# A change to a kernel

A Trainium2 kernel in Tile for eight cores. Each change is traced through the code before it is run; then its result is given, and at the end why.

## The inputs

From the reference program:

~~~python
kernel_name = 'mk_adj_resnorm_d1_adj_1024_4cbaf3'
_drawn_inputs = setup_float32
def setup_float32(seed: int = 0):
    np.random.seed(seed)
    _w = jnp.asarray
    def _rec_inputs():
        import jax
        import jax.numpy as jnp
        _gk = jax.random.key(0)
        x = -0.0002928 + 1 * jax.random.normal(jax.random.fold_in(_gk, 1), (4096, 1024), jnp.float32)
        _w = (1.0 + jnp.arange(4096, dtype=jnp.float32)) ** -0.5
        _w = _w / _w.mean()
        _pij = jnp.clip(0.0078125 * _w[:, None] * _w[None, :], 0.0, 1.0)
        _a = jax.random.uniform(jax.random.fold_in(_gk, 2), (4096, 4096)) < _pij
        _af = _a.astype(jnp.float32)
        adj = _af
        return x, adj
    x, adj = _rec_inputs()
    def _L0_gnn_setup():
        import jax, jax.numpy as jnp
        import numpy as np
        N = 4096
        D_IN = 1024
        H = 16
        DH = D_IN // H
        ALPHA = 0.2
        MASK_VAL = -65500.0
        key = jax.random.key(0)
        ks = jax.random.split(key, 7)
        x = jax.random.normal(ks[0], (N, D_IN), dtype=jnp.float32)
        adj = jax.random.randint(ks[1], (N, N), 0, 2).astype(jnp.float32)
        s = 1.0 / np.sqrt(D_IN)
        W_seq = jax.random.normal(ks[2], (D_IN, D_IN), dtype=jnp.float32) * s
        a1 = jax.random.normal(ks[3], (DH,), dtype=jnp.float32) / np.sqrt(DH)
        a2 = jax.random.normal(ks[4], (DH,), dtype=jnp.float32) / np.sqrt(DH)
        W_out = jax.random.normal(ks[5], (D_IN, D_IN), dtype=jnp.float32) * s
        b_out = jax.random.normal(ks[6], (D_IN,), dtype=jnp.float32) * 0.01
        return {'x': x, 'adj': adj, 'W_seq': W_seq, 'a1': a1, 'a2': a2, 'W_out': W_out, 'b_out': b_out}
    _L0_gnn_all = _L0_gnn_setup()
    _L0_gnn_in = {k: v for k, v in _L0_gnn_all.items() if k in ('W_seq', 'a1', 'a2', 'W_out', 'b_out', )}
    del _L0_gnn_all
    return {
        "x": x,
        "adj": adj,
        "L0_gnn_W_seq": _L0_gnn_in["W_seq"],
        "L0_gnn_a1": _L0_gnn_in["a1"],
        "L0_gnn_a2": _L0_gnn_in["a2"],
        "L0_gnn_W_out": _L0_gnn_in["W_out"],
        "L0_gnn_b_out": _L0_gnn_in["b_out"],
    }
def setup_float32(seed=0):
    import zlib
    import numpy as np
    out = dict(_drawn_inputs(seed))
    spreads = {}
    factors = {'L0_gnn_b_out': 6.155}
    for name, (base, spread) in spreads.items():
        noise = np.random.default_rng([zlib.crc32(name.encode()), seed]).standard_normal(out[name].shape)
        drawn = base * np.exp(spread * noise) if base else spread * noise
        out[name] = jnp.asarray(drawn.astype(out[name].dtype))
    for name, factor in factors.items():
        out[name] = (out[name] * factor).astype(out[name].dtype)
    return out
def setup_inputs():
    return {k: jnp.asarray(v).astype(jnp.bfloat16) for k, v in setup_float32(0).items()}
~~~

## The kernel

This version passes the check below.

~~~python
from contextlib import ExitStack
from concourse import bass, mybir
from concourse import replica_groups as RG
from concourse.libnrt import PhysicalAddress, get_dma_mask_from_physical
from concourse.masks import make_identity
A = mybir.ActivationFunctionType
O = mybir.AluOpType
AX = mybir.AxisListType
BF = mybir.dt.bfloat16
F32 = mybir.dt.float32
P = 128
H = 16
DH = 64
E1 = 65
NG = 4
HG = H // NG
VW = HG * E1
GW = 4 * (VW + HG) + 2 * (VW + HG) + 2
SCORE_LIMIT = 30.0
DEN_LIMIT = 1e-3
def input_shard_spec():
    return {"adj": (("core_a", "core_b", "hbm"), None)}
def kernel(tc, ins, outs):
    nc = tc.nc
    x, adj = ins["x"], ins["adj"]
    wseq, wout = ins["L0_gnn_W_seq"], ins["L0_gnn_W_out"]
    a1, a2, bout = ins["L0_gnn_a1"], ins["L0_gnn_a2"], ins["L0_gnn_b_out"]
    out = outs[0]
    groups = [list(range(8))]
    es = ExitStack()
    with es:
        keep = es.enter_context(tc.sbuf_pool(name="keep", bufs=1))
        ident = keep.tile([P, P], BF, name="ident")
        make_identity(nc, ident[:])
        ones = keep.tile([1, P], BF, name="ones")
        mh = keep.tile([P, 1], F32, name="mh")
        nc.vector.memset(mh[:], -0.5)
        chk = keep.tile([P, 16], F32, name="chk")
        flag = keep.tile([1, 1], mybir.dt.int32, name="flag")
        bo = keep.tile([1, 1024], BF, name="bo")
        R16 = keep.tile([P, 4, H], BF, name="R16")
        sk = keep.tile([P, 4, H, 2], F32, name="sk")
        Bf = keep.tile([P, 4, H], F32, name="Bf")
        Bp = keep.tile([P, 2, H], F32, name="Bp")
        abd = keep.tile([P, 2, 2], BF, name="abd")
        Wa = keep.tile([P, NG, 8, 16], BF, name="Wa")
        hidT = keep.tile([P, 8, 512], BF, name="hidT")
        adjD = keep.tile([P, 4, 5, 512], BF, name="adjD")
        adjX = keep.tile([P, 4, 3, 512], BF, name="adjX")
        An = keep.tile([P, 4, 4, 3, P], BF, name="An")
        Vs = [keep.tile([P, 8, GW], BF, name=f"V{g}") for g in range(NG)]
        Vf = [v[:].rearrange("p r f -> p (r f)") for v in Vs]
        W = Vf[3][:, 0:8192].rearrange("p (g k c) -> p g k c", g=NG, k=8)
        stg = [Vf[3][:, 8192:10752]] + [Vf[2][:, i * 2560:(i + 1) * 2560] for i in range(3)]
        stg = [v.rearrange("p (t j c) -> p t j c", t=4, j=5) for v in stg]
        xs = Vf[2][:, 7680:11776].rearrange("p (t c) -> p t c", t=4)
        rpool = es.enter_context(tc.sbuf_pool(name="rpool", bufs=3))
        body = ExitStack()
        prem = body.enter_context(tc.sbuf_pool(name="prem", bufs=1))
        work = body.enter_context(tc.sbuf_pool(name="work", bufs=4, reuse_waits="tile"))
        xw = body.enter_context(tc.sbuf_pool(name="xw", bufs=6, reuse_waits="tile"))
        small = body.enter_context(tc.sbuf_pool(name="small", bufs=2))
        psA = body.enter_context(tc.psum_pool(name="psA", bufs=2, reuse_waits="tile"))
        psX = body.enter_context(tc.psum_pool(name="psX", bufs=6, reuse_waits="tile"))
        def bank():
            px = psX.tile([P, 512], F32, name="px")
            return px[:]
        def bbank():
            return bank().bitcast(BF).rearrange("p (k c) -> p k c", k=8)
        nc.vector.memset(ones[:], 1.0)
        def vviews(g):
            full = Vs[g][:]
            V = full[:, :, 0:4 * VW].rearrange("p r (t h e) -> p r t h e", t=4, e=E1)
            o = 4 * VW
            C = full[:, :, o:o + 4 * HG].rearrange("p r (t h) -> p r t h", t=4)
            o += 4 * HG
            nC = full[:, :, o:o + 2 * HG].rearrange("p r (t h) -> p r t h", t=2)
            o += 2 * HG
            Vp = full[:, :, o:o + 2 * VW].rearrange("p r (t h e) -> p r t h e", t=2, e=E1)
            return V, C, nC, Vp
        def make_R(h):
            pr = bank()
            for t in range(4):
                nc.tensor.matmul(pr[:, t * P:(t + 1) * P], R16[:, t, h:h + 1].broadcast_to([P, P]), ident[:], start=True, stop=True)
            rb = rpool.tile([P, 512], BF, name="rb")
            nc.scalar.copy(rb[:], pr[:])
            return rb
        with body:
            xT = hidT
            adjDf = adjD[:].rearrange("p q j i -> p (q j i)")
            xsf = Vf[2][:, 7680:11776]
            WT = [v.rearrange("p (c k) -> p c k", c=2) for v in (adjDf[:, 7680:9728], xsf[:, 0:2048], xsf[:, 2048:4096], xsf[:, 0:2048])]
            wv = wseq.rearrange("(k p) c -> p k c", p=P)
            nc.vector.memset(abd[:], 0.0)
            pid = nc.sync.partition_id()
            nc.scalar.dma_start(out=W[:, 0], in_=wv[:, :, 0:256])
            for w, aw in ((0, a1), (1, a2)):
                for hh in range(2):
                    nc.scalar.dma_start(out=abd[hh * DH:(hh + 1) * DH, hh, w:w + 1], in_=aw[:, None])
            for t in range(0, 4, 2):
                nc.sync.dma_start(out=xs[:, t:t + 2, :], in_=x[bass.ds(pid * 512 + t * P, 2 * P), :].rearrange("(t p) c -> p t c", p=P))
            adv = adj.rearrange("(t p) (q c) -> p t q c", p=P, q=4)
            def load_adj(q, after=None):
                st = stg[q]
                for dst, lo, hi in ((An[:, :, q, 0:2, :].rearrange("p t j c -> p t (j c)"), 0, 256),
                                    (st[:, :, 0:2, :].rearrange("p t j c -> p t (j c)"), 256, 512),
                                    (An[:, :, q, 2, :], 512, 640),
                                    (st[:, :, 2:5, :].rearrange("p t j c -> p t (j c)"), 640, 1024)):
                    d = nc.sync.dma_start(out=dst, in_=adv[:, :, q, lo:hi])
                    if after is not None:
                        tc.add_manual_dep(d.ins, after.ins.name, mybir.DependencyInfo(mybir.DependencyClass.Sync, mybir.DependencyReason.DATA), reason="bulk load behind the first exchange")
            for q in range(2):
                load_adj(q)
            nc.sync.dma_start(out=W[:, 1], in_=wv[:, :, 256:512])
            flip = [1]
            def pcopy(dst, src):
                flip[0] ^= 1
                if flip[0]:
                    nc.scalar.copy(dst, src)
                else:
                    nc.vector.tensor_copy(dst, src)
            def W_T(g):
                for c2 in range(2):
                    pt = bbank()
                    for k in range(8):
                        nc.tensor.transpose(pt[:, k, :], W[:, g, k, c2 * P:(c2 + 1) * P], ident[:])
                    pcopy(WT[g][:, c2, :].rearrange("p (k j) -> p k j", k=8), pt)
            def W_a(g):
                psw = bank()[:, 0:64].rearrange("p (k c j) -> p k c j", k=8, c=2)
                for c2 in range(2):
                    for k in range(8):
                        nc.tensor.matmul(psw[:, k, c2, :], WT[g][:, c2, k * P:(k + 1) * P], abd[:].rearrange("p a b -> p (a b)"), start=True, stop=True)
                pw = psw.rearrange("p k c j -> p k (c j)")
                nc.vector.tensor_copy(Wa[:, g, :, 0:8], pw)
                nc.vector.tensor_tensor(Wa[:, g, :, 8:16], pw, Wa[:, g, :, 0:8], op=O.subtract)
            def scores(g):
                pssc = bank()[:, 0:64].rearrange("p (t c) -> p t c", t=4)
                for t in range(4):
                    for k in range(8):
                        nc.tensor.matmul(pssc[:, t], xT[:, k, t * P:(t + 1) * P], Wa[:, g, k, :], start=(k == 0), stop=(k == 7))
                hs = slice(g * HG, (g + 1) * HG)
                lo = small.tile([P, 4, 8], F32, name="lo")
                nc.scalar.copy(lo[:], pssc[:, :, 8:16])
                nc.vector.tensor_tensor(sk[:, :, hs, :].rearrange("p t h w -> p t (h w)"), pssc[:, :, 0:8], lo[:], op=O.add)
                s1v = sk[:, :, hs, 0]
                s2v = sk[:, :, hs, 1]
                mine = prem.tile([P, GW], BF, name=f"mine{g}")
                Vm = mine[:, 0:4 * VW].rearrange("p (t h e) -> p t h e", t=4, e=E1)
                o = 4 * VW
                Cm = mine[:, o:o + 4 * HG].rearrange("p (t h) -> p t h", t=4)
                o += 4 * HG
                nCm = mine[:, o:o + 2 * HG].rearrange("p (t h) -> p t h", t=2)
                o += 2 * HG
                Vp = mine[:, o:o + 2 * VW].rearrange("p (t h e) -> p t h e", t=2, e=E1)
                nc.scalar.activation(Bf[:, :, hs], s2v, A.Exp)
                nc.scalar.activation(Bp[:, :, hs], s2v[:, 0:2], A.Exp, scale=0.2)
                nc.scalar.activation(Cm, s2v, A.Exp, scale=-0.8)
                nc.scalar.copy(Vm[:, :, :, DH], Bf[:, :, hs])
                nc.scalar.copy(Vp[:, :, :, DH], Bp[:, :, hs])
                nc.gpsimd.tensor_scalar(nCm, Cm[:, 0:2, :], -1.0, None, op0=O.mult)
                nc.scalar.activation(R16[:, :, hs], s1v, A.Exp, scale=0.8)
                nc.gpsimd.memset(mine[:, GW - 2:GW], 0.0)
                if g == NG - 1:
                    sq = small.tile([P, 2, 4 * H], F32, name="sq")
                    nc.vector.tensor_tensor(sq[:].rearrange("p w n -> p n w"), sk[:].rearrange("p t h w -> p (t h) w"), sk[:].rearrange("p t h w -> p (t h) w"), op=O.mult)
                    nc.vector.tensor_reduce(out=mine[:, GW - 2:GW - 1], in_=sq[:, 1, :], op=O.max, axis=AX.X)
                    nc.vector.tensor_reduce(out=chk[:, 8:9], in_=sq[:, 0, :], op=O.max, axis=AX.X)
                return mine, Vm, Vp, hs
            W_T(0)
            for t in range(4):
                pt = bbank()
                for k in range(8):
                    nc.tensor.transpose(pt[:, k, :], xs[:, t, k * P:(k + 1) * P], ident[:])
                pcopy(xT[:, :, t * P:(t + 1) * P], pt)
                if t == 2:
                    W_a(0)
            def adjT(q):
                st = stg[q]
                for dst, src, n in ((adjD[:, q, 0:2], st[:, :, 0:2, :], 2), (adjD[:, q, 2:4], st[:, :, 2:4, :], 2),
                                    (adjD[:, q, 4:5], st[:, :, 4:5, :], 1), (adjX[:, q, 0:2], An[:, :, q, 0:2, :], 2),
                                    (adjX[:, q, 2:3], An[:, :, q, 2:3, :], 1)):
                    pt = bbank().rearrange("p (a t) c -> p a t c", a=2)
                    for jj in range(n):
                        for t in range(4):
                            nc.tensor.transpose(pt[:, jj, t, :], src[:, t, jj, :], ident[:])
                    pcopy(dst.rearrange("p a (t i) -> p a t i", t=4), pt[:, 0:n])
            rbs = {}
            last = [None]
            def seqV(g):
                mine, Vm, Vp, hs = scores(g)
                for th in range(2):
                    ps = bank().rearrange("p (t h e) -> p t h e", t=2, e=DH)
                    for t2 in range(2):
                        t = th * 2 + t2
                        for k in range(8):
                            nc.tensor.matmul(
                                ps[:, t2].rearrange("p h e -> p (h e)"), xT[:, k, t * P:(t + 1) * P],
                                W[:, g, k, :], start=(k == 0), stop=(k == 7))
                    tsl = slice(th * 2, th * 2 + 2)
                    last[0] = nc.vector.tensor_tensor(
                        Vm[:, tsl, :, 0:DH], ps, Bf[:, tsl, hs, None].broadcast_to([P, 2, HG, DH]), op=O.mult)
                    if th == 0:
                        nc.vector.tensor_tensor(
                            Vp[:, :, :, 0:DH], ps, Bp[:, :, hs, None].broadcast_to([P, 2, HG, DH]), op=O.mult)
                return mine
            def send(cc, i, g, mine):
                return cc.remote_dma_broadcast_einops(Vs[g][:], mine[:], remote_sem=cc.sems[i], repeat="R p f -> S p R f")
            hids = [None]
            hd = {}
            DJ = ((1, 2, 3), (1, 3, 4), (0, 2, 0), (0, 3, 1), (1, 1, 2))
            XJ = ((0, 0), (0, 1), (1, 0))
            def start_head(h):
                rb = rbs[h] if h in rbs else make_R(h)
                dg = work.tile([P, 4, P], BF, name="dg")
                nc.vector.tensor_tensor(dg[:], rb[:].rearrange("p (t i) -> p t i", t=4), ident[:, None, :].broadcast_to([P, 4, P]), op=O.mult)
                hd[h] = {"rb": rb, "dg": dg, "n": 0, "late": [], "acc": None}
            def stage_a(h, q):
                g, hh = divmod(h, HG)
                V, C, nC, Vp = vviews(g)
                d = hd[h]
                rb, dg = d["rb"], d["dg"]
                xt = []
                for xi, (dr, t) in enumerate(XJ):
                    rm = bank()
                    for ib in range(4):
                        nc.tensor.matmul(rm[:, ib * P:(ib + 1) * P], An[:, ib, q, xi, :], dg[:, ib, :], start=True, stop=True)
                    Tx = xw.tile([P, 512], BF, name="Tx")
                    nc.scalar.activation(Tx[:], rm, A.Relu, bias=nC[:, 2 * q + dr, t, hh:hh + 1])
                    xt.append(Tx)
                T = work.tile([P, 5, 512], BF, name="T")
                for dr, t, s in DJ:
                    nc.vector.tensor_scalar(T[:, s, :], rb[:], C[:, 2 * q + dr, t, hh:hh + 1], None, op0=O.max)
                    if s == 4:
                        nc.gpsimd.tensor_tensor(T[:, 3:5], T[:, 3:5], adjD[:, q, 3:5], op=O.mult)
                nc.vector.tensor_tensor(T[:, 0:3], T[:, 0:3], adjD[:, q, 0:3], op=O.mult)
                d[q] = (xt, T)
            def stage_b(h, q):
                g, hh = divmod(h, HG)
                V, C, nC, Vp = vviews(g)
                d = hd[h]
                xt, T = d.pop(q)
                if d["acc"] is None:
                    d["acc"] = psA.tile([P, 4, E1], F32, name="acc")
                acc = d["acc"]
                def mm(stat, mov):
                    for ib in range(4):
                        n = d["n"]
                        d["n"] += 1
                        nc.tensor.matmul(acc[:, ib, :], stat[:, ib * P:(ib + 1) * P], mov, start=(n == 0), stop=(n == 175))
                for xi, (dr, t) in enumerate(XJ):
                    mm(adjX[:, q, xi, :], Vp[:, 2 * q + dr, t, hh, :])
                for a in d["late"]:
                    mm(*a)
                for xi, (dr, t) in enumerate(XJ):
                    mm(xt[xi][:], V[:, 2 * q + dr, t, hh, :])
                for dr, t, s in DJ[2:]:
                    mm(T[:, s, :], V[:, 2 * q + dr, t, hh, :])
                d["late"] = [(T[:, s, :], V[:, 2 * q + dr, t, hh, :]) for dr, t, s in DJ[0:2]]
                if q == 3 or (h < 2 and q == 1):
                    for a in d["late"]:
                        mm(*a)
                    d["late"] = []
            def finish_head(h):
                acc = hd.pop(h)["acc"]
                rec = work.tile([P, 4], F32, name="rec")
                nc.vector.reciprocal(rec[:], acc[:, :, DH])
                if h == 0:
                    nc.vector.tensor_scalar(chk[:, 9:13], rec[:], SCORE_LIMIT ** 2 * DEN_LIMIT, None, op0=O.mult)
                if h % 2 == 0:
                    hids[0] = work.tile([P, 4, 2, DH], BF, name="hid")
                hid = hids[0]
                for ib in range(4):
                    nc.scalar.activation(hid[:, ib, h % 2, :], acc[:, ib, 0:DH], A.Copy, scale=rec[:, ib:ib + 1])
            def pair_T(h):
                hid = hids[0]
                ph = bbank()
                for ib in range(4):
                    nc.tensor.transpose(ph[:, ib, :], hid[:, ib].rearrange("p a e -> p (a e)"), ident[:])
                nc.scalar.copy(hidT[:, h // 2, :], ph[:, 0:4].rearrange("p t i -> p (t i)"))
            with tc.collective(replica_groups=groups, shared_outs=[Vs[0][:]], sems=1) as cc:
                i0 = send(cc, 0, 0, seqV(0))
                cc.wait_inc(cc.sems[0], i0, acquire=[Vs[0][:]])
            for q in range(2, 4):
                load_adj(q, last[0])
            for g in (2, 3):
                d = nc.sync.dma_start(out=W[:, g], in_=wv[:, :, g * 256:(g + 1) * 256])
                tc.add_manual_dep(d.ins, last[0].ins.name, mybir.DependencyInfo(mybir.DependencyClass.Sync, mybir.DependencyReason.DATA), reason="bulk load behind the first exchange")
            adjT(0)
            rbs[0] = make_R(0)
            W_T(1)
            adjT(1)
            W_a(1)
            m1 = seqV(1)
            with tc.collective(replica_groups=groups, shared_outs=[Vs[1][:]], sems=1) as cc:
                i0 = send(cc, 0, 1, m1)
                cc.wait_inc(cc.sems[0], i0, acquire=[Vs[1][:]])
            wo = Vf[0][:, 0:8192].rearrange("p (k c) -> p k c", k=8)
            xs2 = Vf[0][:, 8192:12288].rearrange("p (t c) -> p t c", t=4)
            def load_tail():
                nc.sync.dma_start(out=bo[:], in_=bout[None, :])
                nc.sync.dma_start(out=wo, in_=wout.rearrange("(k p) c -> p k c", p=P))
                nc.sync.dma_start(out=xs2, in_=x[bass.ds(pid * 512, 512), :].rearrange("(t p) c -> p t c", p=P))
            def raise_flag():
                nc.vector.tensor_copy(chk[:, 0:8], Vs[NG - 1][:, :, GW - 2])
                c1 = small.tile([P, 1], F32, name="c1")
                cb = small.tile([P, 1], BF, name="cb")
                nc.vector.tensor_reduce(out=c1[:], in_=chk[:, 0:13], op=O.max, axis=AX.X)
                nc.vector.tensor_scalar(cb[:], c1[:], 1.0 / SCORE_LIMIT ** 2, 1e4, op0=O.mult, op1=O.min)
                pf = bank()
                nc.tensor.matmul(pf[0:1, 0:P], cb[:], ident[:], start=True, stop=True)
                fm = small.tile([1, 1], F32, name="fm")
                nc.vector.tensor_reduce(out=fm[:], in_=pf[0:1, 0:P], op=O.max, axis=AX.X)
                nc.vector.tensor_scalar(flag[:], fm[:], 1.0, None, op0=O.is_gt)
            def exact_attention():
                S2D = nc.dram_tensor("gat_s2", [H, 4096], F32).ap()
                SQD = nc.dram_tensor("gat_seq", [4096, 1024], BF).ap()
                S2b = Vf[1][:, 0:8192].bitcast(F32)
                arow = Vf[1][:, 8192:12288]
                Wf = Vf[2][:, 0:8192].rearrange("p (k c) -> p k c", k=8)
                uu = Vf[2][:, 0:8192].bitcast(F32)
                Pm = Vf[2][:, 8192:12288]
                madj = Vf[3][:, 0:8192].bitcast(F32)
                PT = Vf[3][:, 8192:12288].rearrange("p (j i) -> p j i", j=32)
                dflat = adjD[:].rearrange("p q j i -> p (q j i)")
                seqh = dflat[:, 0:2048].rearrange("p (j e) -> p j e", j=32)
                hidf = dflat[:, 2048:6144].rearrange("p (t c) -> p t c", t=4)
                xj = dflat[:, 6144:7168]
                xTj = dflat[:, 7168:8192].rearrange("p (k n) -> p k n", k=8)
                sqb = dflat[:, 8192:9216]
                xflat = adjX[:].rearrange("p q j i -> p (q j i)")
                tmp = xflat[:, 0:2048].bitcast(F32)
                av2 = xflat[:, 2048:2048 + DH]
                s2c = xflat[:, 2112:2144].bitcast(F32)
                nc.sync.dma_start(out=Wf, in_=wseq.rearrange("(k p) c -> p k c", p=P))
                nc.sync.dma_start(out=av2, in_=a2[None, :].broadcast_to([P, DH]))
                for jb in range(32):
                    rows = slice(jb * P, (jb + 1) * P)
                    nc.sync.dma_start(out=xj, in_=x[rows, :])
                    pt = bbank()
                    for k in range(8):
                        nc.tensor.transpose(pt[:, k, :], xj[:, k * P:(k + 1) * P], ident[:])
                    nc.vector.tensor_copy(xTj, pt)
                    for c in range(2):
                        cs = slice(c * 512, (c + 1) * 512)
                        ps = bank()
                        for k in range(8):
                            nc.tensor.matmul(ps, xTj[:, k, :], Wf[:, k, cs], start=(k == 0), stop=(k == 7))
                        nc.scalar.copy(sqb[:, cs], ps)
                        nc.vector.tensor_tensor(tmp[:, cs].rearrange("p (h e) -> p h e", e=DH), ps.rearrange("p (h e) -> p h e", e=DH), av2[:, None, :].broadcast_to([P, 8, DH]), op=O.mult)
                        nc.vector.tensor_reduce(out=s2c[:, c * 8:(c + 1) * 8], in_=tmp[:, cs].rearrange("p (h e) -> p h e", e=DH), op=O.add, axis=AX.X)
                    nc.sync.dma_start(out=SQD[rows, :], in_=sqb)
                    with nc.allow_non_contiguous_dma(reason="scores are stored transposed"):
                        nc.sync.dma_start(out=S2D[:, rows].rearrange("h j -> j h"), in_=s2c)
                sqv = SQD.rearrange("(j p) (h e) -> p j h e", p=P, e=DH)
                for ib in range(4):
                    nc.sync.dma_start(out=arow, in_=adj[ib * P:(ib + 1) * P, :])
                    nc.vector.tensor_scalar(madj, arow, -1.0, 65500.0, op0=O.add, op1=O.mult)
                    for h in range(H):
                        nc.sync.dma_start(out=S2b, in_=S2D[h:h + 1, :].broadcast_to([P, 4096]))
                        nc.sync.dma_start(out=seqh, in_=sqv[:, :, h, :])
                        nc.vector.tensor_scalar(uu, S2b, sk[:, ib, h, 0:1], None, op0=O.add)
                        nc.vector.scalar_tensor_tensor(uu, uu, 0.2, uu, op0=O.mult, op1=O.max)
                        nc.vector.tensor_tensor(uu, uu, madj, op=O.add)
                        mx = small.tile([P, 1], F32, name="mx")
                        dn = small.tile([P, 1], F32, name="dn")
                        nc.vector.tensor_reduce(out=mx[:], in_=uu, op=O.max, axis=AX.X)
                        nc.vector.tensor_scalar(mx[:], mx[:], -1.0, None, op0=O.mult)
                        nc.scalar.activation(Pm, uu, A.Exp, bias=mx[:], accum_out=dn[:])
                        nc.vector.reciprocal(dn[:], dn[:])
                        for j8 in range(4):
                            pt = bbank()
                            for j in range(8):
                                nc.tensor.transpose(pt[:, j, :], Pm[:, (j8 * 8 + j) * P:(j8 * 8 + j + 1) * P], ident[:])
                            nc.vector.tensor_copy(PT[:, j8 * 8:(j8 + 1) * 8, :], pt)
                        pa = bank()[:, 0:DH]
                        for j in range(32):
                            nc.tensor.matmul(pa, PT[:, j, :], seqh[:, j, :], start=(j == 0), stop=(j == 31))
                        nc.scalar.activation(hidf[:, ib, h * DH:(h + 1) * DH], pa, A.Copy, scale=dn[:])
                    pt = bbank()
                    for k in range(8):
                        nc.tensor.transpose(pt[:, k, :], hidf[:, ib, k * P:(k + 1) * P], ident[:])
                    nc.vector.tensor_copy(hidT[:, :, ib * P:(ib + 1) * P], pt)
                for po, cs in zip(pos0, CS):
                    nc.tensor.matmul(po, ones[:], bo[:, cs], start=True, stop=False)
                    po_mm(po, 0, cs, range(8))
            steps = [(0, 0), (0, 1), (1, 0), (1, 1), (0, 2), (0, 3), (1, 2), (1, 3)]
            steps += [(h, q) for h in range(2, H) for q in range(4)]
            start_head(0)
            stage_a(0, 0)
            start_head(1)
            ms = {}
            done = []
            for i, (h, q) in enumerate(steps):
                if i + 1 < len(steps):
                    stage_a(*steps[i + 1])
                for hf, at in list(done):
                    if at + 1 == i:
                        finish_head(hf)
                    if at + 3 == i:
                        if hf % 2:
                            pair_T(hf)
                        done.remove((hf, at))
                stage_b(h, q)
                if q == 1 and 0 < h < H - 1:
                    start_head(h + 1)
                if q == 3:
                    done.append((h, i))
                if (h, q) == (4, 1):
                    load_tail()
                if (h, q) == (12, 1):
                    raise_flag()
                if (h, q) == (13, 1):
                    unsafe = nc.values_load(flag[:])
                if i == 1:
                    adjT(2)
                if i == 2:
                    adjT(3)
                if i in (3, 5):
                    g = 2 if i == 3 else 3
                    W_T(g)
                    W_a(g)
                if i in (4, 6):
                    g = 2 if i == 4 else 3
                    ms[g] = seqV(g)
                    if g == 3:
                        with tc.collective(replica_groups=groups, shared_outs=[v[:] for v in Vs[2:4]], sems=2) as cc:
                            i0 = send(cc, 0, 2, ms[2])
                            i1 = send(cc, 1, 3, ms[3])
                            cc.wait_inc(cc.sems[0], i0, acquire=[Vs[2][:]])
                            cc.wait_inc(cc.sems[1], i1, acquire=[Vs[3][:]])
            def po_mm(po, ib, cs, ks):
                for k in ks:
                    nc.tensor.matmul(po, hidT[:, k, ib * P:(ib + 1) * P], wo[:, k, cs], start=False, stop=(k == 7))
            CS = (slice(0, 512), slice(512, 1024))
            pos0 = []
            for cs in CS:
                po = bank()
                nc.tensor.matmul(po, ones[:], bo[:, cs], start=True, stop=False)
                po_mm(po, 0, cs, range(7))
                pos0.append(po)
            acc = hd.pop(H - 1)["acc"]
            rec = work.tile([P, 4], F32, name="rec")
            nc.vector.reciprocal(rec[:], acc[:, :, DH])
            hid = hids[0]
            ph = bbank()
            for ib in range(4):
                hv = hid[:, ib, 1, :]
                if ib % 2:
                    nc.scalar.activation(hv, acc[:, ib, 0:DH], A.Copy, scale=rec[:, ib:ib + 1])
                else:
                    nc.vector.tensor_scalar(hv, acc[:, ib, 0:DH], rec[:, ib:ib + 1], None, op0=O.mult)
            for ib in range(4):
                nc.tensor.transpose(ph[:, ib, :], hid[:, ib].rearrange("p a e -> p (a e)"), ident[:])
                dst = hidT[:, H // 2 - 1, ib * P:(ib + 1) * P]
                if ib % 2:
                    nc.scalar.copy(dst, ph[:, ib, :])
                else:
                    nc.vector.tensor_copy(dst, ph[:, ib, :])
                if ib == 0:
                    for po, cs in zip(pos0, CS):
                        po_mm(po, 0, cs, (7,))
            with tc.If(unsafe, preferred_fallthrough_block=False):
                exact_attention()
            ob = adjX[:].rearrange("p q j i -> p (q j i)")[:, 0:4096].rearrange("p (t c) -> p t c", t=4)
            Gs = [Vf[g][:, 0:8192].rearrange("p (r c) -> p r c", r=8) for g in (1, 2, 3)]
            Gs.append(adjD[:].rearrange("p q j i -> p (q j i)")[:, 0:8192].rearrange("p (r c) -> p r c", r=8))
            z = [Vf[1][:, 8192 + 2048 * i:8192 + 2048 * (i + 1)].bitcast(F32) for i in range(2)]
            u = [Vf[2][:, 8192 + 2048 * i:8192 + 2048 * (i + 1)].bitcast(F32) for i in range(2)]
            ex = [adjX[:].rearrange("p q j i -> p (q j i)")[:, 4096 + 1024 * i:4096 + 1024 * (i + 1)] for i in range(2)]
            ov = out.rearrange("(r t p) c -> p r t c", p=P, t=4)
            cco = body.enter_context(tc.collective(replica_groups=groups, shared_outs=Gs, sems=6))
            for ib in range(4):
                zt = z[ib % 2]
                ut = u[ib % 2]
                et = ex[ib % 2]
                st = small.tile([P, 2, 6], F32, name="st")
                mv_ = small.tile([P, 2], F32, name="mv_")
                rs = small.tile([P, 1], F32, name="rs")
                nm = small.tile([P, 1], F32, name="nm")
                for c in range(2):
                    cs = CS[c]
                    if ib == 0:
                        po = pos0[c]
                    else:
                        po = bank()
                        nc.tensor.matmul(po, ones[:], bo[:, cs], start=True, stop=False)
                        po_mm(po, ib, cs, range(8))
                    nc.scalar.activation(et[:, cs], po, A.Exp)
                    relu_x = nc.vector.scalar_tensor_tensor(ut[:, cs], po, 0.0, xs2[:, ib, cs], op0=O.max, op1=O.add)
                    if ib == 1 and c == 0:
                        tc.add_manual_dep(relu_x.ins, first_done.ins.name, mybir.DependencyInfo(mybir.DependencyClass.NoSync, mybir.DependencyReason.DATA), reason="finish the first block of rows first")
                    nc.vector.scalar_tensor_tensor(zt[:, cs], et[:, cs], 1.0, ut[:, cs], op0=O.min, op1=O.add)
                    nc.vector.bn_stats(out=st[:, c, :], in_=zt[:, cs])
                nc.vector.bn_aggr(out=mv_[:], in_=st[:])
                sd = small.tile([P, 1], F32, name="sd")
                nc.vector.tensor_scalar(sd[:], mv_[:, 1:2], 1e-5, None, op0=O.add)
                nc.gpsimd.tensor_tensor(rs[:], sd[:], mh[:], op=O.pow)
                nc.vector.scalar_tensor_tensor(nm[:], mv_[:, 0:1], -1.0, rs[:], op0=O.mult, op1=O.mult)
                if ib == 0:
                    nc.scalar.activation(ob[:, ib, CS[0]], zt[:, CS[0]], A.Identity, scale=rs[:], bias=nm[:])
                    first_done = nc.vector.tensor_scalar(ob[:, ib, CS[1]], zt[:, CS[1]], rs[:], nm[:], op0=O.mult, op1=O.add)
                else:
                    nc.scalar.activation(ob[:, ib, :], zt[:], A.Identity, scale=rs[:], bias=nm[:])
                pieces = ((2 * ib, CS[0]), (2 * ib + 1, CS[1])) if ib < 2 else ((ib + 2, slice(0, 1024)),)
                for arm in tc.SwitchCoreId([mybir.EngineType.Pool, mybir.EngineType.SP], n=128):
                    rank = arm.logical % 8
                    base = arm.logical - rank
                    tgt = RG.logical_to_physical_core_id(base, arm.node_id_4)
                    pa = PhysicalAddress.from_phys(tgt, node_id=arm.node_id_4)
                    if rank == 0:
                        if ib == 0:
                            cco.wait_entry_barrier(synchronizes=Gs)
                        tot = 0
                        for r in range(1, 8):
                            src = RG.logical_to_physical_core_id(base + r, arm.node_id_4)
                            tot += get_dma_mask_from_physical(src, tgt).bit_count()
                        for si, cs in pieces:
                            cco.wait_inc(cco.sems[si], tot, acquire=[Gs[ib][:, :, cs]])
                        nc.sync.dma_start(out=ov[:, 0, ib, :], in_=ob[:, ib, :])
                        for si, cs in pieces:
                            for r in range(1, 8):
                                nc.sync.dma_start(out=ov[:, r, ib, cs], in_=Gs[ib][:, r, cs])
                    else:
                        mask = get_dma_mask_from_physical(arm.pa.phys, tgt)
                        for si, cs in pieces:
                            cco.remote_dma(Gs[ib][:, rank, cs], ob[:, ib, cs], remote_sem=cco.sems[si], pid=pa.pnc, routing_id=pa.rid, dma_engine_mask=mask)
~~~

## The check

Each version is built for the chip and then run in the instruction-level simulator with its race detector on. The run must end, and the outputs must be finite and agree with the reference within bounds. A version can fail by a data race, a semaphore race, a deadlock, NaN or inf, wrong values, a read of memory that it has not written, or a refusal by the build. The simulator fills memory that was never written with NaN and refuses most reads of bytes that still belong to an earlier tile. Tile gives a tile its slot at its first write; tiles of one tag take their slots in the order in which the code first writes them, while other ready work may be reordered; a deadlock over slots is found when the kernel is built. The race detector takes semaphore waits and drains, with what follows from them, as order. Queue order serves between TensorE's matmuls and transposes, except in the row-tile case below; on another engine it does not order a compute instruction's write after an earlier compute instruction's read, whatever the distance. It also counts as data races, when nothing orders them, two engines on one PSUM bank and 32-partition quadrant, reads included; two matmuls from different row tiles of one tiling mode into one bank and quadrant; and two Pool instructions in which different Q7 cores both read or both write the same 16 partitions, the cores being counted from each operand's start partition. A wait on an engine's compute instruction covers its earlier compute instructions. Most reads of SBUF or PSUM bytes last written under another tensor's name are refused, padding included.

## Change 1, to the kernel above

~~~diff
--- before.py
+++ after.py
@@ -313,7 +313,9 @@
                 nc.vector.tensor_scalar(flag[:], fm[:], 1.0, None, op0=O.is_gt)
             def exact_attention():
                 S2D = nc.dram_tensor("gat_s2", [H, 4096], F32).ap()
+                S1D = nc.dram_tensor("gat_s1", [4, H, P], F32).ap()
                 SQD = nc.dram_tensor("gat_seq", [4096, 1024], BF).ap()
+                HD = nc.dram_tensor("gat_hid", [512, 1024], BF).ap()
                 S2b = Vf[1][:, 0:8192].bitcast(F32)
                 arow = Vf[1][:, 8192:12288]
                 Wf = Vf[2][:, 0:8192].rearrange("p (k c) -> p k c", k=8)
@@ -327,56 +329,67 @@
                 xj = dflat[:, 6144:7168]
                 xTj = dflat[:, 7168:8192].rearrange("p (k n) -> p k n", k=8)
                 sqb = dflat[:, 8192:9216]
+                hh_ = dflat[:, 9216:9216 + DH]
                 xflat = adjX[:].rearrange("p q j i -> p (q j i)")
                 tmp = xflat[:, 0:2048].bitcast(F32)
                 av2 = xflat[:, 2048:2048 + DH]
                 s2c = xflat[:, 2112:2144].bitcast(F32)
+                s1c = xflat[:, 2144:2146].bitcast(F32)
+                mx = xflat[:, 2146:2148].bitcast(F32)
+                dn = xflat[:, 2148:2150].bitcast(F32)
+                fb = [bank() for _ in range(3)]
+                fbt = [v.bitcast(BF).rearrange("p (k c) -> p k c", k=8) for v in fb]
                 nc.sync.dma_start(out=Wf, in_=wseq.rearrange("(k p) c -> p k c", p=P))
                 nc.sync.dma_start(out=av2, in_=a2[None, :].broadcast_to([P, DH]))
-                for jb in range(32):
-                    rows = slice(jb * P, (jb + 1) * P)
-                    nc.sync.dma_start(out=xj, in_=x[rows, :])
-                    pt = bbank()
+                with nc.allow_non_contiguous_dma(reason="scores are stored transposed"):
+                    for t in range(4):
+                        nc.sync.dma_start(out=S1D[t].rearrange("h p -> p h"), in_=sk[:, t, :, 0])
+                with tc.For_i(0, 32) as jb:
+                    nc.sync.dma_start(out=xj, in_=x[bass.ds(jb * P, P), :])
+                    pt = fbt[0]
                     for k in range(8):
                         nc.tensor.transpose(pt[:, k, :], xj[:, k * P:(k + 1) * P], ident[:])
                     nc.vector.tensor_copy(xTj, pt)
                     for c in range(2):
                         cs = slice(c * 512, (c + 1) * 512)
-                        ps = bank()
+                        ps = fb[1 + c]
                         for k in range(8):
                             nc.tensor.matmul(ps, xTj[:, k, :], Wf[:, k, cs], start=(k == 0), stop=(k == 7))
                         nc.scalar.copy(sqb[:, cs], ps)
                         nc.vector.tensor_tensor(tmp[:, cs].rearrange("p (h e) -> p h e", e=DH), ps.rearrange("p (h e) -> p h e", e=DH), av2[:, None, :].broadcast_to([P, 8, DH]), op=O.mult)
                         nc.vector.tensor_reduce(out=s2c[:, c * 8:(c + 1) * 8], in_=tmp[:, cs].rearrange("p (h e) -> p h e", e=DH), op=O.add, axis=AX.X)
-                    nc.sync.dma_start(out=SQD[rows, :], in_=sqb)
+                    nc.sync.dma_start(out=SQD[bass.ds(jb * P, P), :], in_=sqb)
                     with nc.allow_non_contiguous_dma(reason="scores are stored transposed"):
-                        nc.sync.dma_start(out=S2D[:, rows].rearrange("h j -> j h"), in_=s2c)
+                        nc.sync.dma_start(out=S2D[:, bass.ds(jb * P, P)].rearrange("h j -> j h"), in_=s2c)
                 sqv = SQD.rearrange("(j p) (h e) -> p j h e", p=P, e=DH)
-                for ib in range(4):
-                    nc.sync.dma_start(out=arow, in_=adj[ib * P:(ib + 1) * P, :])
+                with tc.For_i(0, 4) as ib:
+                    nc.sync.dma_start(out=arow, in_=adj[bass.ds(ib * P, P), :])
                     nc.vector.tensor_scalar(madj, arow, -1.0, 65500.0, op0=O.add, op1=O.mult)
-                    for h in range(H):
-                        nc.sync.dma_start(out=S2b, in_=S2D[h:h + 1, :].broadcast_to([P, 4096]))
-                        nc.sync.dma_start(out=seqh, in_=sqv[:, :, h, :])
-                        nc.vector.tensor_scalar(uu, S2b, sk[:, ib, h, 0:1], None, op0=O.add)
+                    with tc.For_i(0, H) as h:
+                        nc.sync.dma_start(out=S2b, in_=S2D[bass.ds(h, 1), :].broadcast_to([P, 4096]))
+                        nc.sync.dma_start(out=seqh, in_=sqv[:, :, bass.ds(h, 1), :].rearrange("p j o e -> p (j o) e"))
+                        with nc.allow_non_contiguous_dma(reason="one score a partition"):
+                            nc.sync.dma_start(out=s1c, in_=S1D[bass.ds(ib, 1), bass.ds(h, 1), :].rearrange("a b p -> p (a b)"))
+                        nc.vector.tensor_scalar(uu, S2b, s1c, None, op0=O.add)
                         nc.vector.scalar_tensor_tensor(uu, uu, 0.2, uu, op0=O.mult, op1=O.max)
                         nc.vector.tensor_tensor(uu, uu, madj, op=O.add)
-                        mx = small.tile([P, 1], F32, name="mx")
-                        dn = small.tile([P, 1], F32, name="dn")
-                        nc.vector.tensor_reduce(out=mx[:], in_=uu, op=O.max, axis=AX.X)
-                        nc.vector.tensor_scalar(mx[:], mx[:], -1.0, None, op0=O.mult)
-                        nc.scalar.activation(Pm, uu, A.Exp, bias=mx[:], accum_out=dn[:])
-                        nc.vector.reciprocal(dn[:], dn[:])
+                        nc.vector.tensor_reduce(out=mx, in_=uu, op=O.max, axis=AX.X)
+                        nc.vector.tensor_scalar(mx, mx, -1.0, None, op0=O.mult)
+                        nc.scalar.activation(Pm, uu, A.Exp, bias=mx, accum_out=dn)
+                        nc.vector.reciprocal(dn, dn)
                         for j8 in range(4):
-                            pt = bbank()
+                            pt = fbt[j8 % 2]
                             for j in range(8):
                                 nc.tensor.transpose(pt[:, j, :], Pm[:, (j8 * 8 + j) * P:(j8 * 8 + j + 1) * P], ident[:])
                             nc.vector.tensor_copy(PT[:, j8 * 8:(j8 + 1) * 8, :], pt)
-                        pa = bank()[:, 0:DH]
+                        pa = fb[2][:, 0:DH]
                         for j in range(32):
                             nc.tensor.matmul(pa, PT[:, j, :], seqh[:, j, :], start=(j == 0), stop=(j == 31))
-                        nc.scalar.activation(hidf[:, ib, h * DH:(h + 1) * DH], pa, A.Copy, scale=dn[:])
-                    pt = bbank()
+                        nc.scalar.activation(hh_, pa, A.Copy, scale=dn)
+                        nc.sync.dma_start(out=HD[bass.ds(ib * P, P), bass.ds(h * DH, DH)], in_=hh_)
+                nc.sync.dma_start(out=hidf, in_=HD.rearrange("(t p) c -> p t c", p=P))
+                for ib in range(4):
+                    pt = fbt[ib % 2]
                     for k in range(8):
                         nc.tensor.transpose(pt[:, k, :], hidf[:, ib, k * P:(k + 1) * P], ident[:])
                     nc.vector.tensor_copy(hidT[:, :, ib * P:(ib + 1) * P], pt)
~~~

### Trace

1. Hunks in order.
   - Two DRAM tensors are added: `S1D` [4,16,128] F32 and `HD` [512,1024] BF.
   - New SBUF views: `hh_` in `adjD`; `s1c`, `mx` and `dn` in `adjX`.
   - Three PSUM tiles `fb` (tag `px`, pool `psX`) replace the rotating `bank()` and `bbank()` calls.
   - Four DMAs copy `sk[:, t, :, 0]` to `S1D`.
   - The 32-trip `jb` loop becomes `tc.For_i`, with `bass.ds` indices on `x`, `SQD` and `S2D`.
   - The `ib` and `h` loops become nested `tc.For_i`. The scalar operand `sk[:, ib, h, 0:1]` becomes `s1c`. `mx` and `dn` leave pool `small`. Each head's result goes through `hh_` to `HD`.
   - `HD` is loaded into `hidf`, and a static loop over four row blocks transposes it into `hidT`.

2. Bounds of the SBUF views. `dflat` holds 4*5*512 = 10240 elements, and `hh_` is 9216:9280, inside it. It is clear of `sqb` (8192:9216), `xTj` (7168:8192) and `hidf` (2048:6144). `xflat` holds 4*3*512 = 6144. `s2c` is 2112:2144, or 16 F32. `s1c` is 2144:2146, `mx` 2146:2148 and `dn` 2148:2150, one F32 each. Their byte offsets 4288, 4292 and 4296 are multiples of 4, so the bitcasts keep element alignment. `av2` ends at 2112. No two views overlap, and no SBUF tile is added.

3. PSUM slots. `psX` has six bufs and `psA` two, which is eight banks. At the `If`, the two `pos0` tiles are live, since row block 0 reads them afterwards. `ph` has had its last reads in the four copies before the `If`. Could three simultaneous `fb` tiles deadlock? Two held plus three makes five of six, and even with `ph` counted the total is six. After the branch, `po = bank()` for row block 1 needs one slot. The `fb` tiles have no access after the static transpose loop, so they release. No cycle over slots forms.

4. Tile lifetime across loops. `fb` is created inside `exact_attention`, outside the `For_i` bodies, and its first write is in the first loop: `nc.tensor.transpose(pt[:, k, :], xj...)` for `fb[0]`, and the matmuls for `fb[1]` and `fb[2]`. `fb[0]` and `fb[1]` are used again by `fbt[j8 % 2]` and `fbt[ib % 2]`, and `fb[2]` by `pa`. Can the slot go to another tile in between? No other `px` tile is created inside the function, so nothing competes for it there. How the builder treats a first write inside a dynamic body with later uses outside is not decided by the printed lines. This remains a modest risk.

5. First loop by hand. At jb=0, `x[0:128]` fills `xj`. Eight transposes write 8*128 bf16 = 2048 bytes, one bank. VectorE copies to `xTj`, then eight matmuls write `fb[1]` for c=0 and eight write `fb[2]` for c=1. ScalarE and VectorE both read `ps`. Do those reads collide in a bank? They are the same pair of accesses to one tile, and bank-level dependencies serialize a same-bank pair of two engines. At jb=1 the transposes overwrite `fb[0]`, and the back edge drains and barriers every engine, so the previous `tensor_copy` is over. At jb=31 the rows are 3968:4096, the end of `x` and `SQD`. `S2D` columns end at 4096.

6. DRAM ordering. `S1D` is written by four DMAs before the first loop and read in the innermost loop. The full barriers at 31 back edges lie between. All 4*16*128 values are written: t covers 0..3 and every h and p is named. `SQD` and `S2D` are written in the first loop and read in the second. The last trip's writes precede reads of the same DRAM tensors, which are tracked by tensor. `HD` is written per (ib,h) at rows ib*128 and columns h*64. The last trip gives rows 384:512 and columns 960:1024, so 64 blocks cover it all. The load of `HD` follows as a read of a tensor with recorded writes.

7. Does `s1c` hold what `sk[:, ib, h, 0:1]` held? `S1D[t].rearrange("h p -> p h")` takes `sk[:, t, :, 0]`, so S1D[t,h,p] = sk[p,t,h,0]. The read `S1D[ib, h, :]` as `p (a b)` gives [128,1]. The value matches. It serves as an SBUF F32 pointer scalar, which is legal beside the SBUF input `S2b`; both start at partition 0.

8. Shapes with size-one groups. `sqv[:, :, bass.ds(h, 1), :]` is [128,32,1,64] and is regrouped to [128,32,64]. The j step is 131072 elements and the unit dimension's step is 64. Merging is meaningful because the count is one. A rearrange that demanded equal strides even for a unit dimension would refuse it, and the same holds for `(a b)` in the `S1D` read. The printed lines give no such restriction, so this is a small build risk.

9. Loop values. `jb * P`, `ib * P`, `h * DH` and `h` appear only in DMAs on `nc.sync`. Compute operands have static addresses, which is why `s1c` and `hh_` exist. `x[bass.ds(pid * 512 ...)]` already builds the same kind of expression. `For_i(0, 32)` omits the step, and its default is not printed. Nesting depth is two and one engine uses the values, so register pressure is low.

10. Is `adj[bass.ds(ib * P, P), :]` right? The input is sharded to 512 rows, and ib=3 gives rows 384:512. It is in bounds and equal to the old slice.

11. Inner recurrence. `S2b`, `seqh`, `s1c`, `uu`, `Pm`, `PT` and `hh_` are single buffers rewritten on each trip. Could trip h+1 overwrite `hh_` or `s1c` early? The barrier at the back edge follows a drain. Within a trip, `fbt[0]` is reused at j8=2 after the copy of j8=0, a tracked write after read on one tile. `pa` writes `fb[2]`, whose previous reader was the last trip's activation, before the barrier.

12. Semaphore resets in the loops. Could a reset hit a remote increment? The third collective waits `cc.sems[0]` and `cc.sems[1]` long before, and `cco` is entered after the `If`. Core 0 reaches `wait_entry_barrier` only afterwards. The `cco.remote_dma` sends raise the collective's own `cco.sems`, not a loop semaphore. No unordered clear is seen.

13. Is the branch taken? The projected scores have spread near 1, so their squares stay far below 900. The denominator term reaches the flag as 0.001/den. With the smallest expected row degree near 16, every den stays far above 0.001. `flag` is 0 and the body is skipped. The values come from the unchanged fallthrough path: `pos0` is complete after `po_mm(po, 0, cs, (7,))`, and `hidT` is whole.

14. Weighing. No race, missing write or slot cycle was found. The riskiest new access is the `fb` tiles used across dynamic bodies, closed by the slot count (2 + 3 of 6) and the barrier at each back edge. Next is the unit-dimension regrouping, a build question. A pass is the likelier result, and a refusal by the build is the main alternative.

Verdict before the run: it passes the check (chance of passing: 76 in 100).

### Result

The version passed the check.

## Why change 1 passed

A near version deadlocked:

~~~text
concourse.bass_interp.DeadlockException: Deadlock detected!
Tile px_6004 (needed by I-5968, BassTileLoopBlock from kernel.py::363) is waiting for a slot of tag 'px' (without tag= or offset=, a tile's tag is its name) of pool 'psX' (bufs=6); only 2 of that tag's slots are held (by px_5877, px_5886), but this control-flow block can't start until as many are free as its body uses.
If the tiles on a line above must be live at the same time, raise bufs= for their tag or give some of them another tag.
Core 0, ins I-6079, InstDMACopy from kernel.py::388 deadlocked waiting for instruction I-6078, InstDMACopy from kernel.py::387 to complete in instruction I-6079
[cut]
~~~

From that version to this one:

~~~diff
--- before.py
+++ after.py
@@ -338,4 +338,6 @@
                 mx = xflat[:, 2146:2148].bitcast(F32)
                 dn = xflat[:, 2148:2150].bitcast(F32)
+                fb = [bank() for _ in range(3)]
+                fbt = [v.bitcast(BF).rearrange("p (k c) -> p k c", k=8) for v in fb]
                 nc.sync.dma_start(out=Wf, in_=wseq.rearrange("(k p) c -> p k c", p=P))
                 nc.sync.dma_start(out=av2, in_=a2[None, :].broadcast_to([P, DH]))
@@ -345,5 +347,5 @@
                 with tc.For_i(0, 32) as jb:
                     nc.sync.dma_start(out=xj, in_=x[bass.ds(jb * P, P), :])
-                    pt = bbank()
+                    pt = fbt[0]
                     for k in range(8):
                         nc.tensor.transpose(pt[:, k, :], xj[:, k * P:(k + 1) * P], ident[:])
@@ -351,5 +353,5 @@
                     for c in range(2):
                         cs = slice(c * 512, (c + 1) * 512)
-                        ps = bank()
+                        ps = fb[1 + c]
                         for k in range(8):
                             nc.tensor.matmul(ps, xTj[:, k, :], Wf[:, k, cs], start=(k == 0), stop=(k == 7))
@@ -377,9 +379,9 @@
                         nc.vector.reciprocal(dn, dn)
                         for j8 in range(4):
-                            pt = bbank()
+                            pt = fbt[j8 % 2]
                             for j in range(8):
                                 nc.tensor.transpose(pt[:, j, :], Pm[:, (j8 * 8 + j) * P:(j8 * 8 + j + 1) * P], ident[:])
                             nc.vector.tensor_copy(PT[:, j8 * 8:(j8 + 1) * 8, :], pt)
-                        pa = bank()[:, 0:DH]
+                        pa = fb[2][:, 0:DH]
                         for j in range(32):
                             nc.tensor.matmul(pa, PT[:, j, :], seqh[:, j, :], start=(j == 0), stop=(j == 31))
@@ -388,5 +390,5 @@
                 nc.sync.dma_start(out=hidf, in_=HD.rearrange("(t p) c -> p t c", p=P))
                 for ib in range(4):
-                    pt = bbank()
+                    pt = fbt[ib % 2]
                     for k in range(8):
                         nc.tensor.transpose(pt[:, k, :], hidf[:, ib, k * P:(k + 1) * P], ident[:])
~~~

The place most likely to break is PSUM slot space at the loops. `pos0` holds two of the six `px` slots across the branch, because row block 0 reads both tiles afterwards, so four are free.

The near version called `pt = bbank()` in `for j8 in range(4)` and `pa = bank()[:, 0:DH]` inside the `h` loop, which makes five `px` tiles in the `ib` loop's body. Its message states the deciding rule: the "control-flow block can't start until as many are free as its body uses", with only `px_5877` and `px_5886` held, which are likely the `pos0` pair. Five needed against four free never resolves. The named loop block is, by line count, the `ib` loop. The `jb` loop needed three and fitted.

This version writes `fb = [bank() for _ in range(3)]` before the loops and reuses `fbt[j8 % 2]` and `fb[2]`. The bodies then create no `px` tile; the three `fb` tiles get their slots at their first writes, in the `jb` loop, and two plus three is five of six. The transposes alternate over two banks, with each copy tracked as a reader. The starting kernel had many more `bank()` calls in the same `tc.If` body and passed, but it had no loop block there that had to find all its slots at once.

On a chip. No chip run of this version is shown, and a pass in the simulator leaves that open.

The trace in hindsight. The forecast was right. Step 3 decided it: two `pos0` tiles plus three `fb` tiles, five of six, or six with `ph`. It recounts correctly, though the rule that a loop block reserves slots for its whole body was not known to it.

Step 12 is false in "The third collective waits `cc.sems[0]` and `cc.sems[1]` long before": `cc.wait_inc` executes nothing by default; this core's later accesses of `Vs[2]` and `Vs[3]` wait for the counts.

The result shows that the build accepts what step 4 (tiles first written inside a loop and used after it), step 8 (unit-dimension regrouping) and step 9 (`For_i` without a step) doubted. If the branch was skipped, as step 13 estimates, the run does not test the values that these loops compute, nor that the default step is 1. Steps 4, 8 and 9 left these to unseen builder behaviour. That `flag` is 0, in step 13, is an estimate; no printed run shows it.

To carry over. When unrolled code moves into a Tile loop while other tiles hold slots of a tag across it, count the tiles of that tag that the loop's body uses, nested loops included, against `bufs` less those slots. Rotation through slots that served straight-line code does not then help: the loop block can't start until as many are free, or already held by its body's own tiles, as its body uses.
